# A change to a kernel

A Trainium2 kernel in Tile. Each change is traced through the code before it is run; then its result is given, and at the end why.

## The inputs

From the reference program:

~~~python
kernel_name = 'mk_recurrent_d1_jaxref_r8_f6554f'
_drawn_inputs = setup_inputs
def setup_inputs(seed: int=0):
    np.random.seed(seed)
    _w = jnp.asarray
    def _L0_attn_setup():
        import jax, jax.numpy as jnp
        import numpy as np
        B, L, D = (2, 256, 256)
        H, G, E = (16, 4, 128)
        KV = H // G
        OUT = D
        key = jax.random.key(seed)
        ks = jax.random.split(key, 12)
        s_in = 1.0 / np.sqrt(D)
        s_o = 1.0 / np.sqrt(H * E)
        return {'x': jax.random.normal(ks[0], (B, L, D), jnp.float32), 'Wq': jax.random.normal(ks[1], (D, H * E), jnp.float32) * s_in, 'bq': jnp.zeros((H * E,), jnp.float32), 'Wk': jax.random.normal(ks[2], (D, KV * E), jnp.float32) * s_in, 'bk': jnp.zeros((KV * E,), jnp.float32), 'Wv': jax.random.normal(ks[3], (D, KV * E), jnp.float32) * s_in, 'bv': jnp.zeros((KV * E,), jnp.float32), 'Wo': jax.random.normal(ks[4], (H * E, OUT), jnp.float32) * s_o, 'bo': jnp.zeros((OUT,), jnp.float32), 'gamma': jnp.ones((OUT,), jnp.float32), 'beta': jnp.zeros((OUT,), jnp.float32)}
    _L0_attn_in = _L0_attn_setup()
    def _L0_ffn_setup():
        import jax, jax.numpy as jnp
        import numpy as np
        HIDDEN = 256
        INTER = 1024
        BATCH, LOCAL_SEQ = (2, 512)
        key = jax.random.key(seed)
        k1, k2, k3 = jax.random.split(key, 3)
        h_shard = jax.random.normal(k1, (BATCH, LOCAL_SEQ, HIDDEN), dtype=jnp.float32)
        w_gate_up = jax.random.normal(k2, (2 * INTER, HIDDEN), dtype=jnp.float32) * 0.02
        w_down = jax.random.normal(k3, (HIDDEN, INTER), dtype=jnp.float32) * 0.02
        return {'h_shard': h_shard, 'w_gate_up': w_gate_up, 'w_down': w_down}
    _L0_ffn_in = _L0_ffn_setup()
    _d = {'L0_attn_x': _L0_attn_in['x'], 'L0_attn_Wq': _L0_attn_in['Wq'], 'L0_attn_bq': _L0_attn_in['bq'], 'L0_attn_Wk': _L0_attn_in['Wk'], 'L0_attn_bk': _L0_attn_in['bk'], 'L0_attn_Wv': _L0_attn_in['Wv'], 'L0_attn_bv': _L0_attn_in['bv'], 'L0_attn_Wo': _L0_attn_in['Wo'], 'L0_attn_bo': _L0_attn_in['bo'], 'L0_attn_gamma': _L0_attn_in['gamma'], 'L0_attn_beta': _L0_attn_in['beta'], 'L0_ffn_w_gate_up': _L0_ffn_in['w_gate_up'], 'L0_ffn_w_down': _L0_ffn_in['w_down']}
    _x0 = _d['L0_attn_x']
    _d['L0_attn_x'] = jax.random.normal(jax.random.fold_in(jax.random.key(seed), 1), (4, 512, 256), dtype=_x0.dtype)
    del _x0
    return _d
def setup_inputs(seed=0):
    import zlib
    import numpy as np
    out = dict(_drawn_inputs(seed))
    spreads = {'L0_attn_bq': (0.0, 0.8),
     'L0_attn_bk': (0.0, 0.8),
     'L0_attn_bv': (0.0, 0.8),
     'L0_attn_bo': (0.0, 0.8),
     'L0_attn_gamma': (1.0, 0.6),
     'L0_attn_beta': (0.0, 0.8)}
    factors = {'L0_attn_Wq': 8.0,
     'L0_attn_Wk': 8.0,
     'L0_attn_Wv': 8.0,
     'L0_attn_Wo': 8.0,
     'L0_ffn_w_gate_up': 2.798}
    for name, (base, spread) in spreads.items():
        noise = np.random.default_rng([zlib.crc32(name.encode()), seed]).standard_normal(out[name].shape)
        drawn = base * np.exp(spread * noise) if base else spread * noise
        out[name] = jnp.asarray(drawn.astype(out[name].dtype))
    for name, factor in factors.items():
        out[name] = (out[name] * factor).astype(out[name].dtype)
    return out
~~~

## The kernel

This version passes the check below.

~~~python
import math
from contextlib import ExitStack, contextmanager, nullcontext
import concourse.bass as bass
import concourse.tile as tile
from concourse import mybir
from concourse.bass import ds, ts
from concourse.masks import make_identity
from concourse._compat import with_exitstack
F32 = mybir.dt.float32
F32R = mybir.dt.float32r
AF = mybir.ActivationFunctionType
ALU = mybir.AluOpType
PSUM = bass.MemoryType.PSUM
DRAM = bass.MemoryType.DRAM
P = 128
EPS = 1e-5
MASK = -1e9
HIGHEST = 3.4028235e38
TUNE = {}
@with_exitstack
def kernel_body(
    ctx: ExitStack,
    tc: tile.TileContext,
    x: bass.AP,
    wq: bass.AP,
    bqT: bass.AP,
    wk: bass.AP,
    bkT: bass.AP,
    wv: bass.AP,
    bvT: bass.AP,
    wo: bass.AP,
    bo: bass.AP,
    gamma: bass.AP,
    beta: bass.AP,
    wguT: bass.AP,
    wdT: bass.AP,
    out: bass.AP,
):
    nc = tc.nc
    B, L, D = x.shape
    E = bqT.shape[0]
    H = bqT.shape[1]
    KV = bkT.shape[1]
    G = H // KV
    INTER = wdT.shape[0]
    NT = L // P
    ND = D // P
    NI = INTER // P
    assert E == P and L == 512 and KV * E == 512 and G == 4 and ND == 2
    SCALE = 1.0 / math.sqrt(E)
    const = ctx.enter_context(tc.tile_pool(name="const", bufs=1))
    work = ctx.enter_context(tc.tile_pool(name="work", bufs=2))
    psum = ctx.enter_context(tc.tile_pool(name="psum", bufs=2, space=PSUM))
    dram = ctx.enter_context(tc.tile_pool(name="dram", bufs=1, space=DRAM))
    def pair(tag, bufs, name, n=512):
        return work.tile([P, 2, n], F32R, tag=tag, bufs=bufs, name=name)
    def split_psum(dst, src, bias=None):
        hi, lo = dst[:, 0], dst[:, 1]
        if bias is None:
            first = nc.scalar.copy(hi, src)
            nc.vector.tensor_tensor(lo, src, hi.bitcast(F32), ALU.subtract)
        else:
            first = nc.scalar.activation(hi, src, AF.Identity, bias=bias)
            nc.vector.scalar_tensor_tensor(lo, src, bias, hi.bitcast(F32), ALU.add, ALU.subtract)
        return first
    def product(out_ap, lhs, rhs, first, last, **kw):
        nc.tensor.matmul(out_ap, lhs[0], rhs[0], start=first, stop=False, **kw)
        nc.tensor.matmul(out_ap, lhs[0], rhs[1], start=False, stop=False, **kw)
        nc.tensor.matmul(out_ap, lhs[1], rhs[0], start=False, stop=last, **kw)
    def split_sbuf(dst, src, hi_on, lo_on):
        if hi_on is nc.scalar:
            nc.scalar.copy(dst[0], src)
        else:
            hi_on.tensor_scalar(dst[0], src, 1.0, 1.0, ALU.mult, ALU.mult)
        lo_on.tensor_tensor(dst[1], src, dst[0].bitcast(F32), ALU.subtract)
    def load_w(name, views, hi_on=None, lo_on=None):
        st = work.tile([P, 1024], F32, tag="stage", bufs=2, name=f"st_{name}")
        at = 0
        for v in views:
            n = math.prod(v.shape[1:])
            dst = st[:, ds(at, n)]
            if len(v.shape) == 3:
                dst = dst.rearrange("p (a n) -> p a n", a=v.shape[1])
            nc.sync.dma_start(dst, v)
            at += n
        w = work.tile([P, 2, 1024], F32R, tag="w", bufs=10, name=f"w_{name}")
        n = 512
        for k in range(1024 // n):
            split_sbuf(
                (w[:, 0, ts(k, n)], w[:, 1, ts(k, n)]), st[:, ts(k, n)], hi_on or nc.gpsimd, lo_on or nc.gpsimd
            )
        return w
    def load_x(b, tag):
        t = work.tile([P, NT, D], F32, tag=tag, bufs=2, name=f"x_{b}")
        src = x[b].rearrange("(t p) d -> p t d", p=P)
        if b == 0:
            for i in range(NT):
                (nc.sync, nc.scalar)[i % 2].dma_start(t[:, i], src[:, i])
        else:
            nc.sync.dma_start(t, src)
        return t
    gu_v = wguT.rearrange("(c p) (u f) -> c p u f", p=P, u=2)
    wd_v = wdT.rearrange("(f p) n -> p f n", p=P)
    wq_v = wq.rearrange("(c p) (r g e) -> c g p r e", p=P, r=G, g=KV)
    wo_v = wo.rearrange("(r g e) n -> g e r n", r=G, g=KV)
    def load_first():
        st = work.tile([P, ND, 2, 2, P], F32, tag="stage", bufs=2, name="st_gu0")
        w = work.tile([P, 2, 1024], F32R, tag="w", bufs=10, name="w_gu0")
        wv_ = w.rearrange("p s (c u f n) -> p s c u f n", c=ND, u=2, f=2)
        for f in range(2):
            for c in range(ND):
                (nc.sync, nc.scalar)[c].dma_start(st[:, c, :, f], gu_v[c][:, :, ts(f, P)])
        for f in range(2):
            split_sbuf((wv_[:, 0, :, :, f], wv_[:, 1, :, :, f]), st[:, :, :, f], nc.scalar, nc.gpsimd)
        return w
    xs = {0: load_x(0, "xT")}
    ident = const.tile([P, P], F32, name="ident")
    make_identity(nc, ident)
    mhalf = const.tile([P, NT], F32, name="mhalf")
    nc.gpsimd.memset(mhalf, -0.5)
    warm = const.tile([P, 1], F32, name="warm")
    nc.scalar.activation(warm, mhalf[:, 0:1], AF.Silu)
    mv = const.tile([P, B, NT, 2], F32, name="mv")
    rstd = const.tile([P, B, NT], F32, name="rstd")
    def moments(dst, src, name):
        st = work.tile([P, nc.vector.BN_STATS_DIM], F32, tag="st", bufs=4, name=name)
        nc.vector.bn_stats(st, src)
        nc.vector.bn_aggr(dst, st)
    def inverse_root(dst, var):
        nc.vector.tensor_scalar(dst, var, EPS, 1.0, ALU.add, ALU.mult)
        nc.gpsimd.tensor_tensor(dst, dst, mhalf[:, : dst.shape[1]], ALU.pow)
    def stats(b, t0, t1):
        for t in range(t0, t1):
            moments(mv[:, b, t], xs[b][:, t], f"st_{b}_{t}")
        inverse_root(rstd[:, b, t0:t1], mv[:, b, t0:t1, 1])
    xT_dram = [dram.tile([P, ND, 2, L], F32, tag=f"xT{b}", name=f"xT_dram_{b}") for b in range(B)]
    fin_dram = [dram.tile([P, NT, 3, D], F32, tag=f"fin{b}", name=f"fin_dram_{b}") for b in range(B)]
    def normed(b, t):
        xn = work.tile([P, D], F32, tag="xn", bufs=3, name=f"xn_{b}_{t}")
        nc.vector.tensor_scalar(
            xn, xs[b][:, t], mv[:, b, t, 0:1], rstd[:, b, t : t + 1], ALU.subtract, ALU.mult
        )
        nc.sync.dma_start(fin_dram[b][:, t, 0], xn)
        return xn
    xT = {}
    def transposed(b, t):
        if t == 0:
            xT[b] = [pair("pt", 4, f"xT_{b}_{c}") for c in range(ND)]
        xn = [normed(b, t), normed(b, t + 1)]
        pt = psum.tile([P, ND, 2, P], F32, tag="t", bufs=2, name=f"pxt_{b}_{t}")
        for c in range(ND):
            for k in range(2):
                nc.tensor.transpose(pt[:, c, k], xn[k][:, ts(c, P)], ident)
        for c in range(ND):
            dst = xT[b][c][:, :, ds(t * P, 2 * P)]
            split_psum(dst, pt[:, c].rearrange("p k q -> p (k q)"))
        if t + 2 == NT:
            for c in range(ND):
                nc.sync.dma_start(xT_dram[b][:, c], xT[b][c].bitcast(F32))
    def reload(b):
        xT[b] = [pair("xT", 2, f"xT_{b}_{c}_again") for c in range(ND)]
        for c in range(ND):
            nc.sync.dma_start(xT[b][c].bitcast(F32), xT_dram[b][:, c])
    def x_pair(b, c):
        return xT[b][c][:, 0], xT[b][c][:, 1]
    for t in range(0, NT, 2):
        stats(0, t, t + 2)
        transposed(0, t)
        if t == 0:
            wgu = [load_first()]
    mask = const.tile([P, L], F32, name="mask")
    nc.gpsimd.memset(mask, 0.0)
    nc.gpsimd.affine_select(
        out=mask[:, ds(L - P, P)],
        in_=mask[:, ds(L - P, P)],
        compare_op=ALU.is_ge,
        fill=MASK / SCALE,
        base=0,
        pattern=[[-1, P]],
        channel_multiplier=1,
    )
    for s in range(1, 4):
        wgu.append(
            load_w(
                f"gu{s}",
                [gu_v[c][:, :, ts(s, 256)] for c in range(ND)],
                nc.scalar,
                nc.gpsimd if s == 2 else nc.vector,
            )
        )
    for b in range(1, B):
        xs[b] = load_x(b, ("xT", "xT", "p", "p")[b])
    wd = [load_w(f"d{s}", [wd_v[:, ts(s, 4)]]) for s in range(2)]
    bq_sb = const.tile([P, H], F32, name="bq_sb")
    bk_sb = const.tile([P, KV], F32, name="bk_sb")
    bv_sb = const.tile([P, KV], F32, name="bv_sb")
    bo_sb = const.tile([P, D], F32, name="bo_sb")
    gamma_sb = const.tile([P, D], F32, name="gamma_sb")
    beta_sb = const.tile([P, D], F32, name="beta_sb")
    nc.sync.dma_start(gamma_sb, gamma.partition_broadcast(P))
    nc.sync.dma_start(beta_sb, beta.partition_broadcast(P))
    nc.sync.dma_start(bk_sb, bkT)
    nc.sync.dma_start(bq_sb, bqT)
    nc.sync.dma_start(bv_sb, bvT)
    nc.sync.dma_start(bo_sb, bo.partition_broadcast(P))
    ff_tags = [("s", 2), ("s", 2), ("t", 2), ("t", 2), ("mm", 1), ("c", 1)]
    h_tags = [("q", 6)] * 6 + [("k", 5)] * 2 + [("v", 5)] * 2
    h_last = [("q", 6)] * 2 + [("k", 5)] * 3 + [("v", 5)] * 3
    n_ff, n_h = 0, 0
    latest = {}
    inner = {}
    def gate_up(b, f):
        nonlocal n_ff, n_h
        ps = []
        w = wgu[f // 2]
        for u in range(2):
            tags = ff_tags if b + 1 < B else ff_tags[:4]
            tag, bufs = tags[n_ff % len(tags)]
            n_ff += 1
            ps.append(psum.tile([P, L], F32, tag=tag, bufs=bufs, name=f"pg_{b}_{f}_{u}"))
        parts = 2 if (b, f) == (0, 0) else 1
        n = L // parts
        for m in range(parts):
            for u in range(2):
                for c in range(ND):
                    at = c * 512 + u * 256 + (f % 2) * P
                    hi, lo = x_pair(b, c)
                    product(
                        ps[u][:, ts(m, n)],
                        (w[:, 0, ds(at, P)], w[:, 1, ds(at, P)]),
                        (hi[:, ts(m, n)], lo[:, ts(m, n)]),
                        m == 0 and c == 0,
                        c == ND - 1,
                        skip_group_check=parts > 1,
                    )
        h = work.tile([P, L], F32, tag="ctx", bufs=2, name=f"h_{b}_{f}")
        nc.scalar.activation(h, ps[0], AF.Silu)
        nc.vector.tensor_tensor(h, h, ps[1], ALU.mult)
        tag, bufs = h_tags[n_h % len(h_tags)] if b + 1 < B else h_last[f]
        n_h += 1
        hT = pair(tag, bufs, f"hT_{b}_{f}")
        nc.scalar.copy(hT[:, 0], h)
        nc.vector.tensor_tensor(hT[:, 1], h, hT[:, 0].bitcast(F32), ALU.subtract)
        inner[b, f] = hT
    def down(b, t):
        pd = psum.tile([P, D], F32, tag=f"y{t % 2}", bufs=1, name=f"pd_{b}_{t}")
        for f in range(NI):
            hT = inner[b, f][:, :, ts(t, P)]
            w = wd[f // 4][:, :, ts(f % 4, D)]
            product(pd, (hT[:, 0], hT[:, 1]), (w[:, 0], w[:, 1]), f == 0, f == NI - 1)
        g = work.tile([P, 3, D], F32, tag="gate", bufs=2, name=f"gate_{b}_{t}")
        latest.setdefault("gate", []).append(nc.scalar.activation(g[:, 0], pd, AF.Silu))
        eng = nc.gpsimd if b + 1 < B else nc.vector
        eng.tensor_tensor(g[:, 1], g[:, 0], gamma_sb, ALU.mult)
        eng.tensor_tensor(g[:, 2], g[:, 0], beta_sb, ALU.mult)
        eng.tensor_tensor(g[:, 2], g[:, 2], xs[b][:, t], ALU.add)
        nc.sync.dma_start(fin_dram[b][:, t, 1:], g[:, 1:])
    kT, vv, qT, probs, pT, ctxT = {}, {}, {}, {}, {}, {}
    wqs, wos = {}, {}
    q0, k0 = {}, {}
    banks = ["mm", "c"]
    def free_bank():
        banks.append(banks.pop(0))
        return banks[-1]
    @contextmanager
    def behind(*keys):
        with ExitStack() as stack:
            for k in keys:
                for ins in latest[k]:
                    stack.enter_context(tc.issue_after(ins.ins))
            yield
    def whole(t, tag, bufs, name):
        w = work.tile([P, P], F32, tag=tag, bufs=bufs, name=name)
        nc.gpsimd.tensor_tensor(w, t[:, 0, :P].bitcast(F32), t[:, 1, :P].bitcast(F32), ALU.add)
        return w
    def keys(b, g):
        pk = psum.tile([P, L], F32, tag=free_bank(), bufs=1, name=f"pk_{b}_{g}")
        for c in range(ND):
            at = c * 512 + g * E
            product(pk, (wk_sb[:, 0, ds(at, E)], wk_sb[:, 1, ds(at, E)]), x_pair(b, c), c == 0, c == ND - 1)
        k = pair("k", 5, f"kT_{b}_{g}")
        split_psum(k, pk, bk_sb[:, g : g + 1])
        kT[b, g] = k
        k0[b, g] = whole(k, "k0", 2, f"k0_{b}_{g}")
    def values(b, t):
        pv = psum.tile([P, KV * E], F32, tag=free_bank(), bufs=1, name=f"pv_{b}_{t}")
        for c in range(ND):
            xp = x_pair(b, c)
            product(
                pv,
                (xp[0][:, ts(t, P)], xp[1][:, ts(t, P)]),
                (wv_sb[:, 0, ts(c, 512)], wv_sb[:, 1, ts(c, 512)]),
                c == 0,
                c == ND - 1,
            )
        v = pair("v", 5, f"v_{b}_{t}")
        split_psum(v, pv)
        vv[b, t] = v
    def queries(b, g, r):
        h = r * KV + g
        pq = psum.tile([P, L], F32, tag=free_bank(), bufs=1, name=f"pq_{b}_{h}")
        w = wqs[g]
        for c in range(ND):
            at = c * 512 + r * E
            product(pq, (w[:, 0, ds(at, E)], w[:, 1, ds(at, E)]), x_pair(b, c), c == 0, c == ND - 1)
        q = pair("q", 6, f"qT_{b}_{h}")
        split_psum(q, pq, bq_sb[:, h : h + 1])
        qT[b, g, r] = q
        q0[b, g, r] = whole(q, "q0", 5, f"q0_{b}_{h}")
    pair_p = None
    def scores(b, g, i, r):
        nonlocal pair_p
        n = (i + 1) * P
        k = kT[b, g]
        if r == 0:
            if (b, g, i) == steps[-1]:
                p = pair_p[:, :, 2 * P :]
            elif (b, g, i) == steps[-2]:
                pair_p = work.tile([P, G, 3 * P], F32, tag="p", bufs=2, name="p_last")
                p = pair_p[:, :, : 2 * P]
            else:
                p = work.tile([P, G, n], F32, tag="p", bufs=2, name=f"p_{b}_{g}_{i}")
            least = work.tile([P, G], F32, tag="least", bufs=3, name=f"least_{b}_{g}_{i}")
            total = work.tile([P, G], F32, tag="total", bufs=3, name=f"total_{b}_{g}_{i}")
            probs[b, g, i] = p, least, total
        p, least, total = probs[b, g, i]
        q = qT[b, g, r]
        ps = psum.tile([P, L], F32, tag="s", bufs=2, name=f"ps_{b}_{g}_{i}_{r}")
        if i == 0:
            nc.tensor.matmul(ps[:, :P], q0[b, g, r], k0[b, g], start=True, stop=True)
        else:
            product(
                ps[:, :n],
                (q[:, 0, ts(i, P)], q[:, 1, ts(i, P)]),
                (k[:, 0, :n], k[:, 1, :n]),
                True,
                True,
            )
        pr = p[:, r]
        nc.vector.tensor_tensor_reduce(
            pr,
            ps[:, :n],
            mask[:, ds(L - n, n)],
            scale=-SCALE,
            scalar=HIGHEST,
            op0=ALU.add,
            op1=ALU.min,
            accum_out=least[:, r : r + 1],
        )
        with behind("gate") if (b, g, i) == (0, 0, 0) else nullcontext():
            exp = nc.scalar.activation(
                pr,
                pr,
                AF.Exp,
                bias=least[:, r : r + 1],
                scale=-1.0,
                accum_out=total[:, r : r + 1],
            )
        if r == 0:
            latest["exp"] = []
        latest["exp"].append(exp)
        if (b, g) == (B - 1, KV - 1):
            latest[f"exp{i}"] = latest["exp"]
        latest["dve"] = [nc.vector.reciprocal(total[:, r : r + 1], total[:, r : r + 1])]
        latest["pool"] = [nc.gpsimd.tensor_scalar(pr, pr, total[:, r : r + 1], 1.0, ALU.mult, ALU.mult)]
    def transposed_probs(b, g, i, j):
        p = probs[b, g, i][0]
        pt = psum.tile([P, G, P], F32, tag="t", bufs=2, name=f"pt_{b}_{g}_{i}_{j}")
        for r in range(G):
            nc.tensor.transpose(pt[:, r], p[:, r, ts(j, P)], ident)
        t = pair("pt", 4, f"pT_{b}_{g}_{i}_{j}")
        split_psum(t, pt.rearrange("p r q -> p (r q)"))
        pT[b, g, i, j] = t
    def weighted(b, g, i, j):
        if j == 0:
            tag = "mm" if (b, g, i) == steps[-1] else "c"
            ctxT[b, g, i] = psum.tile([P, G * P], F32, tag=tag, bufs=1, name=f"pc_{b}_{g}_{i}")
        pc = ctxT[b, g, i]
        t = pT.pop((b, g, i, j))
        v = vv[b, j][:, :, ts(g, E)]
        product(pc, (v[:, 0], v[:, 1]), (t[:, 0], t[:, 1]), j == 0, j == i)
        if j == i:
            c = pair("stage" if (b, g, i) == steps[-1] else "ctx", 2, f"ctxT_{b}_{g}_{i}")
            latest["ctx"] = [split_psum(c, pc, bv_sb[:, g : g + 1])]
            ctxT[b, g, i] = c
    acc, ys = {}, {}
    mv2 = const.tile([P, B, NT, 2], F32, name="mv2")
    def projected(b, g, i, r):
        if g == 0 and r == 0 and i % 2 == 0:
            acc[b, i // 2] = psum.tile([P, 2, D], F32, tag=f"y{i // 2}", bufs=1, name=f"py_{b}_{i // 2}")
        py = acc[b, i // 2][:, i % 2]
        c = ctxT[b, g, i]
        product(
            py,
            (c[:, 0, ts(r, P)], c[:, 1, ts(r, P)]),
            (wos[g][:, 0, ts(r, D)], wos[g][:, 1, ts(r, D)]),
            g == 0 and r == 0 and i % 2 == 0,
            g == KV - 1 and r == G - 1,
            skip_group_check=True,
        )
        if g == KV - 1 and r == G - 1:
            if b not in ys:
                ys[b] = work.tile([P, NT, D], F32, tag="stage", bufs=2, name=f"y_{b}")
            nc.vector.tensor_tensor(ys[b][:, i], py, bo_sb, ALU.add)
    def activated(b, tiles):
        t0, t1 = min(tiles), max(tiles) + 1
        nc.scalar.activation(ys[b][:, t0:t1], ys[b][:, t0:t1], AF.Gelu)
    fin = {}
    def load_fin(b, t):
        fin[b, t] = work.tile([P, 3, D], F32, tag="gate", bufs=2, name=f"fin_{b}_{t}")
        nc.sync.dma_start(fin[b, t], fin_dram[b][:, t])
    def finished(b, t, last):
        y = ys[b][:, t]
        f = fin.pop((b, t))
        (nc.vector if last else nc.gpsimd).tensor_tensor(y, y, f[:, 0], ALU.add)
        moments(mv2[:, b, t], y, f"st2_{b}_{t}")
        rs = work.tile([P, 1], F32, tag="rs2", name=f"rs2_{b}_{t}")
        inverse_root(rs, mv2[:, b, t, 1:2])
        nc.vector.scalar_tensor_tensor(y, y, mv2[:, b, t, 0:1], f[:, 1], ALU.subtract, ALU.mult)
        nc.vector.scalar_tensor_tensor(y, y, rs, f[:, 2], ALU.mult, ALU.add)
        nc.sync.dma_start(out[b].rearrange("(t p) d -> t p d", p=P)[t], y)
    for b in range(1, B):
        stats(b, 0, NT)
    wk_sb = load_w("k", [wk.rearrange("(c p) n -> p c n", p=P)])
    wv_sb = load_w("v", [wv.rearrange("(c p) n -> p c n", p=P)])
    def load_group(g, half=None):
        if half != 1:
            wqs[g] = load_w(f"q{g}", [wq_v[c, g] for c in range(ND)])
        if half != 0:
            wos[g] = load_w(f"o{g}", [wo_v[g]])
    load_group(0)
    steps = []
    for b in range(B):
        for g in range(KV):
            order = range(NT)
            if (b, g) == (B - 1, KV - 1):
                order = reversed(order)
            steps += [(b, g, i) for i in order]
    for b in range(B):
        for f in range(NI):
            gate_up(b, f)
            if b > 0 and f < NT:
                down(b - 1, f)
            if b + 1 < B:
                if f in (3, 5):
                    transposed(b + 1, f - 3)
                if b + 2 == B and f == NI - 1:
                    reload(0)
            elif f == 1:
                keys(0, 0)
            elif f < 2:
                pass
            elif f < 6:
                queries(0, 0, f - 2)
            elif f == 6:
                values(0, 0)
            else:
                keys(0, 1)
    for t in range(NT):
        down(B - 1, t)
    for r in range(G):
        scores(0, 0, 0, r)
        if r > 1:
            keys(0, r)
    values(0, 1)
    banks = ["mm"]
    load_group(1)
    def ahead(b, g, n):
        if g == 0 and n + 1 < NT and (b, n) != (0, 0):
            yield values, (b, n + 1)
        if g + 1 < KV:
            yield queries, (b, g + 1, n)
        elif b + 1 < B:
            if n == 0:
                reload(b + 1)
            yield keys, (b + 1, n)
            yield queries, (b + 1, 0, n)
            if n == NT - 1:
                yield values, (b + 1, 0)
    def load_group_behind(g, half):
        with behind("pool"):
            load_group(g, half)
    def finished_behind(b, t):
        with behind("pool", "dve"):
            finished(b, t, False)
    def activated_behind(b, tiles):
        with behind(TUNE.get("gelu_behind", "ctx")):
            activated(b, tiles)
    for s, (b, g, i) in enumerate(steps[:-2]):
        n = s % NT
        chunks = []
        for m, (f, a) in enumerate(ahead(b, g, n)):
            chunks.append((0.01 + 0.3 * m, f, a))
        for r in range(G):
            chunks.append((0.05 + 0.17 * r, scores, steps[s + 1] + (r,)))
            if s + 3 == len(steps):
                chunks.append((0.05 + 0.17 * r + 0.1, scores, steps[s + 2] + (r,)))
        for j in range(i + 1):
            chunks.append((0.2 + 0.4 * j / (i + 1), transposed_probs, (b, g, i, j)))
            chunks.append((0.45 + 0.5 * j / (i + 1), weighted, (b, g, i, j)))
        if s > 0:
            for r in range(G):
                chunks.append((0.1 + 0.12 * r, projected, steps[s - 1] + (r,)))
        if b > 0:
            if (g, n) == TUNE.get("gelu_at", (0, NT - 1)):
                chunks.append((TUNE.get("gelu_pos", 0.0), activated_behind, (b - 1, range(NT))))
                chunks.append((0.6, load_fin, (b - 1, 0)))
            elif g == TUNE.get("fin_g", 1):
                if n + 1 < NT:
                    chunks.append((0.6, load_fin, (b - 1, n + 1)))
                chunks.append((TUNE.get("fin_pos", 0.7), finished_behind, (b - 1, n)))
        if b == 0 and g + 2 < KV and n in (1, 2):
            chunks.append((0.9, load_group_behind, (g + 2, n - 1)))
        for _, f, a in sorted(chunks, key=lambda c: c[0]):
            f(*a)
    before, s1, s0 = steps[-3:]
    for j in range(s1[2] + 1):
        transposed_probs(*s1, j)
    for j in range(s0[2] + 1):
        transposed_probs(*s0, j)
    load_fin(B - 1, steps[-4][2])
    with behind("exp1", "exp0"):
        activated(B - 1, [steps[-4][2]])
    finished(B - 1, steps[-4][2], True)
    for r in range(G):
        projected(*before, r)
        if r == 1:
            for j in range(s1[2] + 1):
                weighted(*s1, j)
    for j in range(s0[2] + 1):
        weighted(*s0, j)
    load_fin(B - 1, before[2])
    activated(B - 1, [before[2]])
    for r in range(G):
        projected(*s1, r)
    finished(B - 1, before[2], True)
    for r in range(G):
        projected(*s0, r)
    for _, _, t in (s1, s0):
        load_fin(B - 1, t)
        activated(B - 1, [t])
        finished(B - 1, t, True)
def kernel(
    L0_attn_x,
    L0_attn_Wq,
    L0_attn_bq,
    L0_attn_Wk,
    L0_attn_bk,
    L0_attn_Wv,
    L0_attn_bv,
    L0_attn_Wo,
    L0_attn_bo,
    L0_attn_gamma,
    L0_attn_beta,
    L0_ffn_w_gate_up,
    L0_ffn_w_down,
):
    import numpy as _np
    import concourse.bacc as _bacc
    from concourse.bass_utils import run_bass_kernel_spmd as _run
    given = {
        "x": L0_attn_x,
        "wq": L0_attn_Wq,
        "bqT": _np.asarray(L0_attn_bq).reshape(-1, P).T,
        "wk": L0_attn_Wk,
        "bkT": _np.asarray(L0_attn_bk).reshape(-1, P).T,
        "wv": L0_attn_Wv,
        "bvT": _np.asarray(L0_attn_bv).reshape(-1, P).T,
        "wo": L0_attn_Wo,
        "bo": L0_attn_bo,
        "gamma": L0_attn_gamma,
        "beta": L0_attn_beta,
        "wguT": _np.asarray(L0_ffn_w_gate_up).T,
        "wdT": _np.asarray(L0_ffn_w_down).T,
    }
    nc = _bacc.Bacc("TRN2", target_bir_lowering=False, num_devices=1, dynamic_dma_scratch_size=1024)
    arrays, args = {}, []
    for name, a in given.items():
        a = _np.ascontiguousarray(a)
        arrays[f"in_{name}_dram"] = a
        args.append(
            nc.dram_tensor(f"in_{name}_dram", a.shape, mybir.dt.from_np(a.dtype), kind="ExternalInput").ap()
        )
    shape = arrays["in_x_dram"].shape
    args.append(nc.dram_tensor("out_0_dram", shape, F32, kind="ExternalOutput").ap())
    with tile.TileContext(nc, schedule_with_timeline_sim=True) as tc:
        kernel_body(tc, *args)
    r = _run(nc, [arrays], core_ids=[0])
    return r.results[0]["out_0_dram"]
~~~

## The check

Each version is built for the chip and then run in the instruction-level simulator with its race detector on. The run must end, and the outputs must be finite and agree with the reference within bounds. A version can fail by a data race, a semaphore race, a deadlock, NaN or inf, wrong values, a read of memory that it has not written, or a refusal by the build. The simulator fills memory that was never written with NaN and refuses most reads of bytes that still belong to an earlier tile. Tile gives a tile its slot at its first write; tiles of one tag take their slots in the order in which the code first writes them, while other ready work may be reordered; a deadlock over slots is found when the kernel is built.

## Change 1, to the kernel above

~~~diff
--- before.py
+++ after.py
@@ -14,6 +14,7 @@
 DRAM = bass.MemoryType.DRAM
 P = 128
 EPS = 1e-5
+S = 32
 MASK = -1e9
 HIGHEST = 3.4028235e38
 TUNE = {}
@@ -67,6 +68,10 @@
         nc.tensor.matmul(out_ap, lhs[0], rhs[0], start=first, stop=False, **kw)
         nc.tensor.matmul(out_ap, lhs[0], rhs[1], start=False, stop=False, **kw)
         nc.tensor.matmul(out_ap, lhs[1], rhs[0], start=False, stop=last, **kw)
+    mhalf = const.tile([P, NT], F32, name="mhalf")
+    nc.gpsimd.memset(mhalf, -0.5)
+    warm = const.tile([P, 1], F32, name="warm")
+    nc.scalar.activation(warm, mhalf[:, 0:1], AF.Silu)
     def split_sbuf(dst, src, hi_on, lo_on):
         if hi_on is nc.scalar:
             nc.scalar.copy(dst[0], src)
@@ -90,36 +95,38 @@
                 (w[:, 0, ts(k, n)], w[:, 1, ts(k, n)]), st[:, ts(k, n)], hi_on or nc.gpsimd, lo_on or nc.gpsimd
             )
         return w
-    def load_x(b, tag):
-        t = work.tile([P, NT, D], F32, tag=tag, bufs=2, name=f"x_{b}")
-        src = x[b].rearrange("(t p) d -> p t d", p=P)
-        if b == 0:
-            for i in range(NT):
-                (nc.sync, nc.scalar)[i % 2].dma_start(t[:, i], src[:, i])
+    p_tiles = [const.tile([P, NT, L], F32, name=f"p{k}") for k in range(2)]
+    def clear(p, n):
+        for t in range(NT - 1):
+            nc.gpsimd.memset(p[:, t, ds(n - P + (t + 1) * S, P - (t + 1) * S)], 0.0)
+    def load_x(b):
+        if b < 2:
+            t = work.tile([P, NT, D], F32, tag="xT", bufs=2, name=f"x_{b}")
         else:
-            nc.sync.dma_start(t, src)
+            t = p_tiles[0][:, ts(b - 2, 2)].rearrange("p a n -> p (a n)").rearrange("p (t d) -> p t d", d=D)
+        if b > 0:
+            nc.sync.dma_start(t, x[b].rearrange("(t p) d -> p t d", p=P))
         return t
     gu_v = wguT.rearrange("(c p) (u f) -> c p u f", p=P, u=2)
     wd_v = wdT.rearrange("(f p) n -> p f n", p=P)
     wq_v = wq.rearrange("(c p) (r g e) -> c g p r e", p=P, r=G, g=KV)
     wo_v = wo.rearrange("(r g e) n -> g e r n", r=G, g=KV)
-    def load_first():
-        st = work.tile([P, ND, 2, 2, P], F32, tag="stage", bufs=2, name="st_gu0")
-        w = work.tile([P, 2, 1024], F32R, tag="w", bufs=10, name="w_gu0")
-        wv_ = w.rearrange("p s (c u f n) -> p s c u f n", c=ND, u=2, f=2)
-        for f in range(2):
-            for c in range(ND):
-                (nc.sync, nc.scalar)[c].dma_start(st[:, c, :, f], gu_v[c][:, :, ts(f, P)])
-        for f in range(2):
-            split_sbuf((wv_[:, 0, :, :, f], wv_[:, 1, :, :, f]), st[:, :, :, f], nc.scalar, nc.gpsimd)
-        return w
-    xs = {0: load_x(0, "xT")}
+    xs = {0: load_x(0)}
+    st_first = work.tile([P, ND, 2, 2, P], F32, tag="stage", bufs=2, name="st_gu0")
+    def load_first(f):
+        for c in range(ND):
+            nc.sync.dma_start(st_first[:, c, :, f], gu_v[c][:, :, ts(f, P)])
+    for t in range(0, NT, 2):
+        for k in range(2):
+            nc.sync.dma_start(xs[0][:, t + k], x[0, ts(t + k, P)])
+        load_first(t // 2)
+    w_first = work.tile([P, 2, 1024], F32R, tag="w", bufs=10, name="w_gu0")
+    def split_first(f):
+        v = w_first.rearrange("p s (c u f n) -> p s c u f n", c=ND, u=2, f=2)
+        for c in range(ND):
+            split_sbuf((v[:, 0, c, :, f], v[:, 1, c, :, f]), st_first[:, c, :, f], nc.scalar, nc.gpsimd)
     ident = const.tile([P, P], F32, name="ident")
     make_identity(nc, ident)
-    mhalf = const.tile([P, NT], F32, name="mhalf")
-    nc.gpsimd.memset(mhalf, -0.5)
-    warm = const.tile([P, 1], F32, name="warm")
-    nc.scalar.activation(warm, mhalf[:, 0:1], AF.Silu)
     mv = const.tile([P, B, NT, 2], F32, name="mv")
     rstd = const.tile([P, B, NT], F32, name="rstd")
     def moments(dst, src, name):
@@ -136,7 +143,7 @@
     xT_dram = [dram.tile([P, ND, 2, L], F32, tag=f"xT{b}", name=f"xT_dram_{b}") for b in range(B)]
     fin_dram = [dram.tile([P, NT, 3, D], F32, tag=f"fin{b}", name=f"fin_dram_{b}") for b in range(B)]
     def normed(b, t):
-        xn = work.tile([P, D], F32, tag="xn", bufs=3, name=f"xn_{b}_{t}")
+        xn = work.tile([P, D], F32, tag="xn", bufs=2, name=f"xn_{b}_{t}")
         nc.vector.tensor_scalar(
             xn, xs[b][:, t], mv[:, b, t, 0:1], rstd[:, b, t : t + 1], ALU.subtract, ALU.mult
         )
@@ -163,22 +170,26 @@
             nc.sync.dma_start(xT[b][c].bitcast(F32), xT_dram[b][:, c])
     def x_pair(b, c):
         return xT[b][c][:, 0], xT[b][c][:, 1]
-    for t in range(0, NT, 2):
-        stats(0, t, t + 2)
-        transposed(0, t)
-        if t == 0:
-            wgu = [load_first()]
+    stats(0, 0, 1)
+    stats(0, 1, 2)
+    transposed(0, 0)
+    split_first(0)
+    stats(0, 2, 4)
+    transposed(0, 2)
+    split_first(1)
+    wgu = [w_first]
     mask = const.tile([P, L], F32, name="mask")
     nc.gpsimd.memset(mask, 0.0)
-    nc.gpsimd.affine_select(
-        out=mask[:, ds(L - P, P)],
-        in_=mask[:, ds(L - P, P)],
-        compare_op=ALU.is_ge,
-        fill=MASK / SCALE,
-        base=0,
-        pattern=[[-1, P]],
-        channel_multiplier=1,
-    )
+    for r in range(G):
+        nc.gpsimd.affine_select(
+            out=mask[ts(r, S), ds(L - S, S)],
+            in_=mask[ts(r, S), ds(L - S, S)],
+            compare_op=ALU.is_ge,
+            fill=MASK / SCALE,
+            base=0,
+            pattern=[[-1, S]],
+            channel_multiplier=1,
+        )
     for s in range(1, 4):
         wgu.append(
             load_w(
@@ -189,14 +200,14 @@
             )
         )
     for b in range(1, B):
-        xs[b] = load_x(b, ("xT", "xT", "p", "p")[b])
+        xs[b] = load_x(b)
     wd = [load_w(f"d{s}", [wd_v[:, ts(s, 4)]]) for s in range(2)]
     bq_sb = const.tile([P, H], F32, name="bq_sb")
     bk_sb = const.tile([P, KV], F32, name="bk_sb")
     bv_sb = const.tile([P, KV], F32, name="bv_sb")
     bo_sb = const.tile([P, D], F32, name="bo_sb")
-    gamma_sb = const.tile([P, D], F32, name="gamma_sb")
-    beta_sb = const.tile([P, D], F32, name="beta_sb")
+    gb_sb = work.tile([P, 2, D], F32, tag="q0", bufs=2, name="gb_sb")
+    gamma_sb, beta_sb = gb_sb[:, 0], gb_sb[:, 1]
     nc.sync.dma_start(gamma_sb, gamma.partition_broadcast(P))
     nc.sync.dma_start(beta_sb, beta.partition_broadcast(P))
     nc.sync.dma_start(bk_sb, bkT)
@@ -204,13 +215,21 @@
     nc.sync.dma_start(bv_sb, bvT)
     nc.sync.dma_start(bo_sb, bo.partition_broadcast(P))
     ff_tags = [("s", 2), ("s", 2), ("t", 2), ("t", 2), ("mm", 1), ("c", 1)]
-    h_tags = [("q", 6)] * 6 + [("k", 5)] * 2 + [("v", 5)] * 2
-    h_last = [("q", 6)] * 2 + [("k", 5)] * 3 + [("v", 5)] * 3
-    n_ff, n_h = 0, 0
+    def h_tiles(b):
+        if b % 2 == 0 or b + 1 == B:
+            for k in range(2 if b % 2 == 0 else 1):
+                t = work.tile([P, 2, G, L], F32R, tag="q", bufs=2, name=f"hq_{b}_{k}")
+                yield from (t[:, :, r] for r in range(G))
+        else:
+            yield from (pair("k", 4, f"hk_{b}_{k}") for k in range(4))
+        if b % 2:
+            yield from (pair("v", 5, f"hv_{b}_{k}") for k in range(4))
+    n_ff = 0
+    places = None
     latest = {}
     inner = {}
     def gate_up(b, f):
-        nonlocal n_ff, n_h
+        nonlocal n_ff, places
         ps = []
         w = wgu[f // 2]
         for u in range(2):
@@ -236,9 +255,9 @@
         h = work.tile([P, L], F32, tag="ctx", bufs=2, name=f"h_{b}_{f}")
         nc.scalar.activation(h, ps[0], AF.Silu)
         nc.vector.tensor_tensor(h, h, ps[1], ALU.mult)
-        tag, bufs = h_tags[n_h % len(h_tags)] if b + 1 < B else h_last[f]
-        n_h += 1
-        hT = pair(tag, bufs, f"hT_{b}_{f}")
+        if f == 0:
+            places = h_tiles(b)
+        hT = next(places)
         nc.scalar.copy(hT[:, 0], h)
         nc.vector.tensor_tensor(hT[:, 1], h, hT[:, 0].bitcast(F32), ALU.subtract)
         inner[b, f] = hT
@@ -269,19 +288,18 @@
                 for ins in latest[k]:
                     stack.enter_context(tc.issue_after(ins.ins))
             yield
-    def whole(t, tag, bufs, name):
-        w = work.tile([P, P], F32, tag=tag, bufs=bufs, name=name)
-        nc.gpsimd.tensor_tensor(w, t[:, 0, :P].bitcast(F32), t[:, 1, :P].bitcast(F32), ALU.add)
-        return w
+    def whole(dst, t):
+        nc.gpsimd.tensor_tensor(dst, t[:, 0, :P].bitcast(F32), t[:, 1, :P].bitcast(F32), ALU.add)
     def keys(b, g):
         pk = psum.tile([P, L], F32, tag=free_bank(), bufs=1, name=f"pk_{b}_{g}")
         for c in range(ND):
             at = c * 512 + g * E
             product(pk, (wk_sb[:, 0, ds(at, E)], wk_sb[:, 1, ds(at, E)]), x_pair(b, c), c == 0, c == ND - 1)
-        k = pair("k", 5, f"kT_{b}_{g}")
+        k = pair("k", 4, f"kT_{b}_{g}")
         split_psum(k, pk, bk_sb[:, g : g + 1])
         kT[b, g] = k
-        k0[b, g] = whole(k, "k0", 2, f"k0_{b}_{g}")
+        k0[b, g] = work.tile([P, P], F32, tag="k0", bufs=2, name=f"k0_{b}_{g}")
+        whole(k0[b, g], k)
     def values(b, t):
         pv = psum.tile([P, KV * E], F32, tag=free_bank(), bufs=1, name=f"pv_{b}_{t}")
         for c in range(ND):
@@ -303,44 +321,45 @@
         for c in range(ND):
             at = c * 512 + r * E
             product(pq, (w[:, 0, ds(at, E)], w[:, 1, ds(at, E)]), x_pair(b, c), c == 0, c == ND - 1)
-        q = pair("q", 6, f"qT_{b}_{h}")
+        if r == 0:
+            qT[b, g] = work.tile([P, 2, G, L], F32R, tag="q", bufs=2, name=f"qT_{b}_{g}")
+            q0[b, g] = work.tile([P, G, P], F32, tag="q0", bufs=2, name=f"q0_{b}_{g}")
+        q = qT[b, g][:, :, r]
         split_psum(q, pq, bq_sb[:, h : h + 1])
-        qT[b, g, r] = q
-        q0[b, g, r] = whole(q, "q0", 5, f"q0_{b}_{h}")
-    pair_p = None
-    def scores(b, g, i, r):
-        nonlocal pair_p
+        whole(q0[b, g][:, r], q)
+    def scores(b, g, i, t):
         n = (i + 1) * P
+        seen = i * P + (t + 1) * S
         k = kT[b, g]
-        if r == 0:
-            if (b, g, i) == steps[-1]:
-                p = pair_p[:, :, 2 * P :]
-            elif (b, g, i) == steps[-2]:
-                pair_p = work.tile([P, G, 3 * P], F32, tag="p", bufs=2, name="p_last")
-                p = pair_p[:, :, : 2 * P]
+        if t == 0:
+            if (b, g, i) in steps[-3:]:
+                p = work.tile([P, NT, n], F32, tag="w", bufs=10, name=f"p_{b}_{g}_{i}")
+                clear(p, n)
             else:
-                p = work.tile([P, G, n], F32, tag="p", bufs=2, name=f"p_{b}_{g}_{i}")
-            least = work.tile([P, G], F32, tag="least", bufs=3, name=f"least_{b}_{g}_{i}")
-            total = work.tile([P, G], F32, tag="total", bufs=3, name=f"total_{b}_{g}_{i}")
+                p = p_tiles[steps.index((b, g, i)) % 2][:, :, L - n :]
+            least = work.tile([P, NT], F32, tag="least", bufs=3, name=f"least_{b}_{g}_{i}")
+            total = work.tile([P, NT], F32, tag="total", bufs=3, name=f"total_{b}_{g}_{i}")
             probs[b, g, i] = p, least, total
         p, least, total = probs[b, g, i]
-        q = qT[b, g, r]
-        ps = psum.tile([P, L], F32, tag="s", bufs=2, name=f"ps_{b}_{g}_{i}_{r}")
+        q = qT[b, g]
+        r = t
+        ps = psum.tile([P, L], F32, tag="s", bufs=2, name=f"ps_{b}_{g}_{i}_{t}")
         if i == 0:
-            nc.tensor.matmul(ps[:, :P], q0[b, g, r], k0[b, g], start=True, stop=True)
+            nc.tensor.matmul(ps[:, :seen], q0[b, g][:, :, ts(t, S)], k0[b, g][:, :seen], start=True, stop=True)
         else:
+            at = ds(i * P + t * S, S)
             product(
-                ps[:, :n],
-                (q[:, 0, ts(i, P)], q[:, 1, ts(i, P)]),
-                (k[:, 0, :n], k[:, 1, :n]),
+                ps[:, :seen],
+                (q[:, 0, :, at], q[:, 1, :, at]),
+                (k[:, 0, :seen], k[:, 1, :seen]),
                 True,
                 True,
             )
-        pr = p[:, r]
+        pr = p[:, t, :seen]
         nc.vector.tensor_tensor_reduce(
             pr,
-            ps[:, :n],
-            mask[:, ds(L - n, n)],
+            ps[:, :seen],
+            mask[:, L - seen :],
             scale=-SCALE,
             scalar=HIGHEST,
             op0=ALU.add,
@@ -365,11 +384,11 @@
         latest["pool"] = [nc.gpsimd.tensor_scalar(pr, pr, total[:, r : r + 1], 1.0, ALU.mult, ALU.mult)]
     def transposed_probs(b, g, i, j):
         p = probs[b, g, i][0]
-        pt = psum.tile([P, G, P], F32, tag="t", bufs=2, name=f"pt_{b}_{g}_{i}_{j}")
-        for r in range(G):
-            nc.tensor.transpose(pt[:, r], p[:, r, ts(j, P)], ident)
+        pt = psum.tile([P, NT, P], F32, tag="t", bufs=2, name=f"pt_{b}_{g}_{i}_{j}")
+        for t in range(NT):
+            nc.tensor.transpose(pt[:, t], p[:, t, ts(j, P)], ident)
         t = pair("pt", 4, f"pT_{b}_{g}_{i}_{j}")
-        split_psum(t, pt.rearrange("p r q -> p (r q)"))
+        latest["pT"] = [split_psum(t, pt.rearrange("p t q -> p (t q)"))]
         pT[b, g, i, j] = t
     def weighted(b, g, i, j):
         if j == 0:
@@ -386,15 +405,16 @@
     acc, ys = {}, {}
     mv2 = const.tile([P, B, NT, 2], F32, name="mv2")
     def projected(b, g, i, r):
-        if g == 0 and r == 0 and i % 2 == 0:
-            acc[b, i // 2] = psum.tile([P, 2, D], F32, tag=f"y{i // 2}", bufs=1, name=f"py_{b}_{i // 2}")
-        py = acc[b, i // 2][:, i % 2]
-        c = ctxT[b, g, i]
+        first = g == 0 and r == 0 and i < 2
+        if first:
+            acc[b, i] = psum.tile([P, 2, D], F32, tag=f"y{i}", bufs=1, name=f"py_{b}_{i}")
+        py = acc[b, i % 2][:, i // 2]
+        c = ctxT[b, g, i].rearrange("p s (t r n) -> p s t r n", t=NT, r=G)
         product(
             py,
-            (c[:, 0, ts(r, P)], c[:, 1, ts(r, P)]),
+            (c[:, 0, :, r], c[:, 1, :, r]),
             (wos[g][:, 0, ts(r, D)], wos[g][:, 1, ts(r, D)]),
-            g == 0 and r == 0 and i % 2 == 0,
+            first,
             g == KV - 1 and r == G - 1,
             skip_group_check=True,
         )
@@ -406,8 +426,8 @@
         t0, t1 = min(tiles), max(tiles) + 1
         nc.scalar.activation(ys[b][:, t0:t1], ys[b][:, t0:t1], AF.Gelu)
     fin = {}
-    def load_fin(b, t):
-        fin[b, t] = work.tile([P, 3, D], F32, tag="gate", bufs=2, name=f"fin_{b}_{t}")
+    def load_fin(b, t, tag="gate"):
+        fin[b, t] = work.tile([P, 3, D], F32, tag=tag, bufs=2, name=f"fin_{b}_{t}")
         nc.sync.dma_start(fin[b, t], fin_dram[b][:, t])
     def finished(b, t, last):
         y = ys[b][:, t]
@@ -458,6 +478,8 @@
                 keys(0, 1)
     for t in range(NT):
         down(B - 1, t)
+    for p in p_tiles:
+        clear(p, L)
     for r in range(G):
         scores(0, 0, 0, r)
         if r > 1:
@@ -490,17 +512,16 @@
         n = s % NT
         chunks = []
         for m, (f, a) in enumerate(ahead(b, g, n)):
-            chunks.append((0.01 + 0.3 * m, f, a))
+            chunks.append((TUNE.get("a0", 0.01) + TUNE.get("a1", 0.3) * m, f, a))
         for r in range(G):
-            chunks.append((0.05 + 0.17 * r, scores, steps[s + 1] + (r,)))
-            if s + 3 == len(steps):
-                chunks.append((0.05 + 0.17 * r + 0.1, scores, steps[s + 2] + (r,)))
+            for m in range(1, 4 if s + 4 == len(steps) else 2 if s + 4 < len(steps) else 0):
+                chunks.append((TUNE.get("s0", 0.05) + TUNE.get("s1", 0.17) * r + 0.1 * (m - 1), scores, steps[s + m] + (r,)))
         for j in range(i + 1):
-            chunks.append((0.2 + 0.4 * j / (i + 1), transposed_probs, (b, g, i, j)))
-            chunks.append((0.45 + 0.5 * j / (i + 1), weighted, (b, g, i, j)))
+            chunks.append((TUNE.get("t0", 0.2) + TUNE.get("t1", 0.4) * j / (i + 1), transposed_probs, (b, g, i, j)))
+            chunks.append((TUNE.get("w0", 0.45) + TUNE.get("w1", 0.5) * j / (i + 1), weighted, (b, g, i, j)))
         if s > 0:
             for r in range(G):
-                chunks.append((0.1 + 0.12 * r, projected, steps[s - 1] + (r,)))
+                chunks.append((TUNE.get("o0", 0.1) + TUNE.get("o1", 0.12) * r, projected, steps[s - 1] + (r,)))
         if b > 0:
             if (g, n) == TUNE.get("gelu_at", (0, NT - 1)):
                 chunks.append((TUNE.get("gelu_pos", 0.0), activated_behind, (b - 1, range(NT))))
@@ -513,15 +534,16 @@
             chunks.append((0.9, load_group_behind, (g + 2, n - 1)))
         for _, f, a in sorted(chunks, key=lambda c: c[0]):
             f(*a)
-    before, s1, s0 = steps[-3:]
+    third, before, s1, s0 = steps[-4:]
+    for m, st in enumerate((third, before, s1, s0)):
+        load_fin(B - 1, st[2], ("gate", "xT")[m // 2])
     for j in range(s1[2] + 1):
         transposed_probs(*s1, j)
     for j in range(s0[2] + 1):
         transposed_probs(*s0, j)
-    load_fin(B - 1, steps[-4][2])
     with behind("exp1", "exp0"):
-        activated(B - 1, [steps[-4][2]])
-    finished(B - 1, steps[-4][2], True)
+        activated(B - 1, [third[2]])
+    finished(B - 1, third[2], False)
     for r in range(G):
         projected(*before, r)
         if r == 1:
@@ -529,15 +551,13 @@
                 weighted(*s1, j)
     for j in range(s0[2] + 1):
         weighted(*s0, j)
-    load_fin(B - 1, before[2])
     activated(B - 1, [before[2]])
     for r in range(G):
         projected(*s1, r)
-    finished(B - 1, before[2], True)
+    finished(B - 1, before[2], False)
     for r in range(G):
         projected(*s0, r)
     for _, _, t in (s1, s0):
-        load_fin(B - 1, t)
         activated(B - 1, [t])
         finished(B - 1, t, True)
 def kernel(
~~~

### Trace

1. The hunks in order.
- `S = 32` is added. `mhalf` and `warm` move up.
- `p_tiles` (two const `[P, 4, 512]`) replace tag "p". `clear` zeroes column tails. `x_2` and `x_3` live in `p_tiles[0]`.
- `load_first` and `split_first` split the first weight load. "xn" goes from 3 to 2 bufs.
- The mask becomes four 32-partition triangles.
- gamma and beta share `gb_sb`, tag "q0".
- `h_tiles` places the FFN tiles in "q" (2 bufs, 16 KiB each), "k" (4) and "v" (5).
- `whole` takes a destination. `queries` writes a slice of a shared `[P,2,G,L]` tile and a slice of a `[P,G,P]` `q0`.
- `scores` takes a 32-query block `t` over all heads. `transposed_probs` and `projected` follow the (t, r, n) order. The y banks are shared by parity of `i`.
- `load_fin` gains a tag. The chunk positions read `TUNE`, and the tail scores three steps ahead.

2. Early names: `mhalf` needs `const`, `P` and `NT`, all defined above it, and its memset precedes `warm`. `x_2` is `p_tiles[0][:, 0:2]`, 2*512 = 1024 floats = 4*256, and `x_3` is `[:, 2:4]`; they are disjoint. `w_first` is written whole by f = 0 and 1 before `gate_up(0, 0)`. These places hold.

3. Mask and probability geometry: block t sees `seen = i*P + (t+1)*S` keys. For i=0, t=0 that is 32 keys with `mask[:, 480:]`; partition r*32+s keeps column c when s >= c. For i=3, t=3, seen = 512. In `p_tiles` the view is `[:, :, L-n:]`, so row t is written up to column 384+(t+1)*32, and `clear(p, L)` zeroes exactly from there to 512. The three last steps use "w" tiles with their own `clear(p, n)`; the largest is 4*384*4 = 6144 bytes in an 8192-byte slot. The transposes read only written columns.

4. Does clearing `p_tiles[0]` hurt `x_3`? `clear` is emitted after `down(B - 1, t)`, the last reader of `xs[3]`, and Tile orders write after read. It does not.

5. Projection order: context columns are (t, r, n), and `c[:, 0, :, r]` gives positions t*32+n, 128 of them. In bank y0, i=0 starts the group and i=2 writes the other half without `first_mm`. The Trainium skill's PSUM page says a matmul without the flag overwrites where the bit is clear, and i=0 cleared the whole bank. g=0 always runs 0,1,2,3, even in batch 3. The values are right.

6. FFN slots: batch 0 uses two "q" tiles, batch 1 uses k*4 and v*4, batch 2 two "q" tiles, batch 3 one "q" and v*4. Can `hq_3_0` deadlock? It needs a batch-2 slot, free after `down(2, 3)`, emitted after `gate_up(3, 3)`. Meanwhile `h_3_0` and `h_3_1` hold both "ctx" slots, while `pg_3_2` and `pg_3_3` hold the s and t banks. `down(2, 0..3)` uses y0, y1 and "gate", none of them held by that wait. Other ready work may be reordered, so the wait is not circular. `qT_0_0` takes the other slot in the same way.

7. Space, in bytes: w 81920, stage 8192, xT 8192, pt 16384, xn 2048, q 32768, k 16384, v 20480, ctx 8192, gate 6144, q0 4096, k0 1024, p_tiles 16384 give 222208. Constants are 512+2048+1024 plus about 440, and the small work tiles about 400. The sum is near 226650. 224 KiB less the 1024 scratch is 228352, so it fits with about 1.7 KB over, unless an unseen reservation takes it.

8. Now who writes all four heads of `q0` before `scores` reads them? Previously `scores(b, g, i, r)` read only `q0[b, g, r]`. Now block t reads `q0[b, g][:, :, ts(t, S)]`, heads 0 to 3, even at t = 0. For the first step, `queries(0, 0, 0..3)` run at f = 2..5 before `scores(0, 0, 0, 0)`, so it is covered.

9. Within a batch, say s = 3, (0,0,3): `ahead` skips `values` because n + 1 = 4, so `queries(0, 1, 3)` is m = 0 at 0.01. `scores(0, 1, 0, 0)` is at 0.05. All heads are written first. At g = 1, 2 `queries` is also m = 0. These transitions hold.

10. Batch boundary, s = 15, (b, g, n) = (0, 3, 3): `ahead` takes the `elif b + 1 < B` branch. `keys(1, 3)` is m = 0 at 0.01, `queries(1, 0, 3)` is m = 1 at 0.01 + 0.3 = 0.31, `values(1, 0)` is at 0.61. `TUNE` is `{}`, so the defaults stand. `scores(*steps[16], t)` = `scores(1, 0, 0, t)` sits at 0.05, 0.22, 0.39, 0.56. The sort therefore emits blocks t = 0 and t = 1 before `queries(1, 0, 3)`.

11. What does t = 0 read? `q0[1, 0][:, :, 0:32]` includes head 3, which `whole(q0[b, g][:, r], q)` with r = 3 writes only at 0.31. Heads 0, 1, 2 were written at s = 12, 13, 14. In the old code head 3 was first read at 0.56, after 0.31, so the order was safe; the new head-wide read breaks it.

12. Could Tile repair it? It builds dependencies in emission order; a later write becomes a write after the read, not its producer. "q0" order is `gb_sb`, `q0_0_0`, `q0_0_1`, `q0_0_2`, `q0_0_3`, `q0_1_0`, so with two slots `q0_1_0` reuses an older tile's bytes. Head 3's 512 bytes there still belong to the earlier tile, which the simulator refuses to read. The same happens at s = 31 and 47.

13. Remaining: "k" with 4 bufs at `keys(1, 3)` needs `kT_0_3` free, whose last scores were emitted at s = 14. The tail's "xT" `load_fin` tiles are 3072 bytes in 4096-byte slots and come after the last `x_pair` use. Neither adds a fault.

14. Weighing: the slot waits and space close, the layout is right. The certain fault, on every schedule, is the read of the unwritten head-3 part of `q0_1_0` at the first batch boundary. The forecast is a refused read of another tile's bytes.

Verdict before the run: it reads memory that it has not written, or goes out of bounds (chance of passing: 4 in 100).

### Result

The version was refused by the build.

~~~text
AssertionError: matmul: the stationary operand (lhsT) lowers to [[512, 128], [128, 4], [1, 32]], which must be a [K, M] pattern with exactly one free dimension (got 3 dims including the partition dim); slice or rearrange lhsT so its free dims merge (the compiler back end: "RHS AP can only have one free dimension")
  line 607, in kernel: kernel_body(tc, *args)
  line 484, in kernel_body: scores(0, 0, 0, r)
  line 348, in scores: nc.tensor.matmul(ps[:, :seen], q0[b, g][:, :, ts(t, S)], k0[b, g][:, :seen], start=True, stop=True)
~~~

## Trying a fix

The build stops at the first `scores(0, 0, 0, r)`. `q0[b, g][:, :, ts(t, S)]` on a `[P, G, P]` tile lowers to [[512, 128], [128, 4], [1, 32]]: the heads step by 128 over runs of 32, so two free dims do not merge. The change's head-wide blocks set this off. `q[:, 0, :, at]` and `c[:, 0, :, r]` are stationary operands with the same slip. A repair must make each one a single free dim. Keeping the head innermost does so: score blocks are contiguous and a head of the context has step 4. Partition p then holds query p // 4, so the mask keeps p - 4c >= 0. Steps 10 and 11 also hold: head 3 comes too late at a batch boundary, so `queries` must precede the first `scores` block, which putting it before `keys` in `ahead` does.

~~~diff
--- before.py
+++ after.py
@@ -181,14 +181,13 @@
     mask = const.tile([P, L], F32, name="mask")
     nc.gpsimd.memset(mask, 0.0)
-    for r in range(G):
-        nc.gpsimd.affine_select(
-            out=mask[ts(r, S), ds(L - S, S)],
-            in_=mask[ts(r, S), ds(L - S, S)],
-            compare_op=ALU.is_ge,
-            fill=MASK / SCALE,
-            base=0,
-            pattern=[[-1, S]],
-            channel_multiplier=1,
-        )
+    nc.gpsimd.affine_select(
+        out=mask[:, ds(L - S, S)],
+        in_=mask[:, ds(L - S, S)],
+        compare_op=ALU.is_ge,
+        fill=MASK / SCALE,
+        base=0,
+        pattern=[[-G, S]],
+        channel_multiplier=1,
+    )
     for s in range(1, 4):
         wgu.append(
@@ -323,9 +322,9 @@
             product(pq, (w[:, 0, ds(at, E)], w[:, 1, ds(at, E)]), x_pair(b, c), c == 0, c == ND - 1)
         if r == 0:
-            qT[b, g] = work.tile([P, 2, G, L], F32R, tag="q", bufs=2, name=f"qT_{b}_{g}")
-            q0[b, g] = work.tile([P, G, P], F32, tag="q0", bufs=2, name=f"q0_{b}_{g}")
-        q = qT[b, g][:, :, r]
+            qT[b, g] = work.tile([P, 2, L, G], F32R, tag="q", bufs=2, name=f"qT_{b}_{g}")
+            q0[b, g] = work.tile([P, P, G], F32, tag="q0", bufs=2, name=f"q0_{b}_{g}")
+        q = qT[b, g][:, :, :, r]
         split_psum(q, pq, bq_sb[:, h : h + 1])
-        whole(q0[b, g][:, r], q)
+        whole(q0[b, g][:, :, r], q)
     def scores(b, g, i, t):
         n = (i + 1) * P
@@ -342,14 +341,15 @@
             probs[b, g, i] = p, least, total
         p, least, total = probs[b, g, i]
-        q = qT[b, g]
+        q = qT[b, g].rearrange("p s n r -> p s (n r)")
         r = t
         ps = psum.tile([P, L], F32, tag="s", bufs=2, name=f"ps_{b}_{g}_{i}_{t}")
         if i == 0:
-            nc.tensor.matmul(ps[:, :seen], q0[b, g][:, :, ts(t, S)], k0[b, g][:, :seen], start=True, stop=True)
+            qf = q0[b, g].rearrange("p n r -> p (n r)")
+            nc.tensor.matmul(ps[:, :seen], qf[:, ts(t, P)], k0[b, g][:, :seen], start=True, stop=True)
         else:
-            at = ds(i * P + t * S, S)
+            at = ts(i * NT + t, P)
             product(
                 ps[:, :seen],
-                (q[:, 0, :, at], q[:, 1, :, at]),
+                (q[:, 0, at], q[:, 1, at]),
                 (k[:, 0, :seen], k[:, 1, :seen]),
                 True,
@@ -410,5 +410,5 @@
             acc[b, i] = psum.tile([P, 2, D], F32, tag=f"y{i}", bufs=1, name=f"py_{b}_{i}")
         py = acc[b, i % 2][:, i // 2]
-        c = ctxT[b, g, i].rearrange("p s (t r n) -> p s t r n", t=NT, r=G)
+        c = ctxT[b, g, i].rearrange("p s (n r) -> p s n r", r=G)
         product(
             py,
@@ -496,6 +496,6 @@
             if n == 0:
                 reload(b + 1)
+            yield queries, (b + 1, 0, n)
             yield keys, (b + 1, n)
-            yield queries, (b + 1, 0, n)
             if n == NT - 1:
                 yield values, (b + 1, 0)
~~~

Every stationary operand now has one free dim: 128 contiguous columns in the scores, 128 columns with step 4 in the projection. Mask, transposes and context all follow the order (t, n, r), and `queries` at 0.01 now precedes the first block at 0.05. Tile sizes are unchanged. The risks are a rule against the strided writes or the step-4 operand, and SBUF space or slot waits that the early refusal hid; together they weigh moderately. Chance of passing: 70 in 100.

The patched version passed the check.

The run confirms the patch as a whole; it was not run on a chip. It cures the fault: the two stationary operands of the scores and the one of the projection get one free dim, and the 32-query blocks over all heads stay. It gives up the four 32-partition mask triangles for one, and the contiguous layout of each head in `q` and `q0`. The swap in `ahead` was not tested alone, so its need is not proven by a run. No further place needs mending.

## Why change 1 failed

The message itself states the deciding rule: a stationary operand is a `[K, M]` pattern with exactly one free dimension. Two free dimensions such as [128, 4] and [1, 32] merge only where the outer step equals the inner count times the inner step. Before the change, `q0[b, g, r]`, `q[:, 0, ts(i, P)]` and `c[:, 0, ts(r, P)]` each took one head in one contiguous run, so they met the rule.

On a chip. The build refuses this version, so no program exists and nothing reaches a chip.

The trace in hindsight. Step 8 quoted `q0[b, g][:, :, ts(t, S)]` but asked only whether its four heads were written. Step 5 accepted `c[:, 0, :, r]` because its 128 positions were the right ones. Both took a column set of the right size and order for a legal stationary operand. Step 5's "The values are right" holds for which values are picked, but step 14's "the layout is right" does not stand.

Step 14's forecast of a refused read did not come about in this version: the build refused it before any read was simulated. The emission order in steps 10 and 11 follows from the printed positions, 0.31 for `queries` against 0.05 for the first `scores`. What the simulator would have made of it was not run. The patched version does not have that order: `ahead` yields `queries` first, at 0.01.

To carry over. When a change regroups the columns of a matmul's stationary operand, write its pattern as steps and counts and check that the free dimensions merge into one. Do this before checking which values it picks.
